# A change to a kernel

A Trainium2 kernel in raw Bass. Each change is traced through the code before it is run; then its result is given, and at the end why.

## The inputs

From the reference program:

~~~python
kernel_name = 'mk_xattn_ffn_d1_seqx_r8_5b15f4'
~~~

The reference program's inputs, by name, type and shape:

~~~text
x: float32 [8, 256, 128]
ctx_1024: float32 [8, 256, 128]
L0_xattn_igate_w: float32 [8, 384]
L0_xattn_igate_b: float32 [8]
L0_xattn_fgate_w: float32 [8, 384]
L0_xattn_fgate_b: float32 [8]
L0_xattn_norm_w: float32 [128]
L0_ffn_shared_up: float32 [2, 64, 128]
L0_ffn_shared_down: float32 [2, 128, 64]
L0_ffn_routed_up: float32 [16, 64, 128]
L0_ffn_routed_down: float32 [16, 128, 64]
L0_ffn_router_w: float32 [16, 128]
~~~

## The kernel

This version passes the check below. Parts that the changes do not touch are left out, as marked.

~~~python
from contextlib import ExitStack
import concourse.bass as bass
from concourse import mybir
P = 128
BATCH, SEQ, DIM = 8, 256, 128
HEADS, HD = 8, 16
TILES = SEQ // P
PAIRS = BATCH // 2
PTILES = 2 * TILES
PTOK = 2 * SEQ
NT = BATCH * TILES
UHEADS = HEADS // 2
VW = 32
ROWS = 2 * HEADS
LO = 32
EXPERTS, TOPK, HID = 16, 4, 64
CHUNKS = EXPERTS // 2 + 1
EPS_LN, EPS_HEAD, EPS_NORMALIZER = 1e-5, 1e-5, 1e-6
LOWEST = -3.0e38
F32 = mybir.dt.float32
F32R = mybir.dt.float32r
ALU = mybir.AluOpType
ACT = mybir.ActivationFunctionType
AX = mybir.AxisListType
CONST_PARTS = [("ident", P), ("blockmask", HEADS * VW), ("spread", 2 * P),
               ("selcol", ROWS), ("normw", DIM), ("reset", PTILES * EXPERTS), ("gwq", 2 * 48),
               ("gwk", 2 * 48), ("gwv", 2 * 48), ("gbias", 1), ("router", EXPERTS)]
CONST_AT, CONSTS = {}, 0
# ... lines 29 to 31 left out
MIN_STEP, F_STEP, G_STEP, M_STEP, SUM_STEP, NEGC_STEP, GATE_STEPS = 1, 2, 3, 4, 5, 6, 6
N_NEG, N_MAX, N_EPS, N_INV, N_SCALED, N_SUM, N_CENTRED, N_VAR, NORM_STEPS = 1, 2, 3, 4, 5, 6, 7, 8, 8
(R_SUM, R_TOP, R_INV, R_ABOVE, R_EQUAL, R_NABOVE, R_RANK, R_PLACE, R_TIES, R_CHOSEN,
 R_PROB, ROUTER_STEPS) = 1, 2, 3, 4, 5, 6, 7, 8, 9, 10, 11, 11
def build(nc, x, ctx_rows, ctx_cols, consts, up_w, down_w, out):
    with ExitStack() as stack:
        def sb(name, shape, dt=F32):
            return stack.enter_context(nc.sbuf_tensor(name, shape, dt))
        def sem(name):
            return stack.enter_context(nc.semaphore(name))
# ... lines 42 to 48 left out
        def const(name, rows=P):
            a, n = CONST_AT[name]
            return cst[0:rows, a:a + n]
        ident = const("ident")
# ... lines 53 to 75 left out
        FM = sb("FM", [ROWS, SEQ])
# ... lines 77 to 86 left out
        D = sb("D", [P, 2, UHEADS, TILES, P])
        C = sb("C", [P, 2, UHEADS, TILES, P])
# ... lines 89 to 101 left out
        y2 = sb("y2", [P, 16, HD])
        x1 = x_sb
        st2 = sb("st2", [P, PTILES, 6])
        mv2 = sb("mv2", [P, PTILES, 2])
# ... lines 106 to 108 left out
        x2hat = sb("x2hat", [P, 2, PTILES, DIM])
        x2T = sb("x2T", [P, PTOK])
        x2hi = sb("x2hi", [P, NT * P], F32R)
        x2lo = sb("x2lo", [P, NT * P], F32R)
# ... lines 113 to 130 left out
        def spare(slot):
            return kflat[:, slot * PTOK:(slot + 1) * PTOK]
        act = [spare(k) for k in range(4)]
        gact = [spare(4 + k) for k in range(4)]
        yT = [spare(8 + k) for k in range(2)]
        res = [spare(10 + k) for k in range(2)]
        gact_hi = [selflat[:, k * PTOK:(k + 1) * PTOK] for k in range(3)]
        gact_lo = [selflat[:, 3 * PTOK:4 * PTOK], Gst[:, :, :].rearrange("p i s -> p (i s)"),
                   Mst[:, :, :].rearrange("p i s -> p (i s)")]
        one1 = sb("one1", [P, 1])
        eps_head = sb("eps_head", [P, 1])
        eps_ln = sb("eps_ln", [P, 1])
        pE = stack.enter_context(nc.psum_tensor("pE", [P, UHEADS, TILES, P], F32))
        pQK = stack.enter_context(nc.psum_tensor("pQK", [P, UHEADS, TILES, P], F32))
        pH = [stack.enter_context(nc.psum_tensor(f"pH{k}", [P, 512], F32)) for k in range(2)]
        pS = stack.enter_context(nc.psum_tensor("pS", [P, 512], F32))
        pT = stack.enter_context(nc.psum_tensor("pT", [P, 512], F32))
        def spread_bank(n):
            return pQK[:, 2 * (n % 2):2 * (n % 2) + 2, :, :].rearrange("p h k s -> p (h k s)")
        def routed(n):
            g, c = divmod(n, CHUNKS)
            return g * (CHUNKS - 1) + min(c + 1, CHUNKS - 1)
        consts_loaded = sem("consts_loaded")
        weights_loaded = sem("weights_loaded")
        x_loaded = [sem(f"x_loaded{i}") for i in range(PAIRS)]
        ctx_loaded = [sem(f"ctx_loaded{i}") for i in range(PAIRS)]
        ctxT_loaded = [sem(f"ctxT_loaded{i}") for i in range(PAIRS)]
        pool_consts = sem("pool_consts")
        dve_consts = sem("dve_consts")
        vx_zeroed = sem("vx_zeroed")
        vx_ready = sem("vx_ready")
        ln1_stats = sem("ln1_stats")
        ln1_moments = sem("ln1_moments")
        ln1_logvar = sem("ln1_logvar")
        ln1_rstd = sem("ln1_rstd")
        ln1_shift = sem("ln1_shift")
        xhat_ready = sem("xhat_ready")
        xhat_half = sem("xhat_half")
        D_zeroed = sem("D_zeroed")
        split_G = sem("split_G")
        qT_in_psum = sem("qT_in_psum")
        qT_ready = sem("qT_ready")
        kmask_zeroed = [sem(f"kmask_zeroed{k}") for k in range(2)]
        kmask_loaded = [sem(f"kmask_loaded{i}") for i in range(PAIRS)]
        gates_in_psum = sem("gates_in_psum")
        gates_ready = sem("gates_ready")
        softplus_steps = sem("softplus_steps")
        gate_steps = sem("gate_steps")
        split_hi = sem("split_hi")
        split_ready = sem("split_ready")
        row_exps = sem("row_exps")
        rows_in_psum = sem("rows_in_psum")
        rows_read = sem("rows_read")
        vw_ready = sem("vw_ready")
        state_in_psum = sem("state_in_psum")
        state_ready = sem("state_ready")
        E_in_psum = sem("E_in_psum")
        QK_in_psum = sem("QK_in_psum")
        exp_done = sem("exp_done")
        D_ready = sem("D_ready")
        C_ready = sem("C_ready")
        hT_in_psum = sem("hT_in_psum")
# ... lines 193 to 227 left out
        gact_lo_ready = sem("gact_lo_ready")
        down_done = sem("down_done")
        yT_ready = sem("yT_ready")
        y_turned = sem("y_turned")
        res_ready = sem("res_ready")
        stored = [sem(f"stored{g}") for g in range(PAIRS)]
        block = stack.enter_context(nc.Block())
        UNITS = 2 * BATCH
        LAST = BATCH - 1
        NCHUNK = PAIRS * CHUNKS
        SLOTS = UNITS + NCHUNK + 3
        SPLIT_FROM, SPLIT_TO = 2, NCHUNK - 3
        LATE = 2
        LAG = 3
        CLOSING = None
        STATS2, RSTD2, SHIFT2, NORM2 = [8, 12, 16, 18], [9, 13, 16, 19], [9, 13, 17, 20], [10, 14, 17, 21]
        TURN_X2, TAKE_X2, LOGITS, DIFFS = [10, 14, 20, 24], [11, 15, 20, 25], [11, CLOSING, 21, 26], [12, CLOSING, 22, 27]
        REXP, ROUTE_A, ROUTE_B, ROUTE_C = [12, CLOSING, 28, 28], [13, 17, 29, 31], [14, 18, 30, 32], [14, 20, 30, 33]
        TURN_GATE, TAKE_GATE, LOW_GATE = [CLOSING, 23, 32, 35], [CLOSING, 23, 32, 35], [CLOSING, 24, 33, 36]
        TAKE_Y = [UNITS + CHUNKS * (g + 1) + LAG - 1 for g in range(PAIRS)]
        TAKE_Y[0] += 3
        TURN_Y = [37, 39] + [s + 2 for s in TAKE_Y[2:]]
        RESIDUAL = [s + 1 for s in TURN_Y]
        WARM_GATES = 5
        WARM_UP = 3
        HOLD = 8
        PIECES = 3
        PW = CHUNKS * P // PIECES
        down_flat = down_sb[:, :, :].rearrange("p c d -> p (c d)")
        down_hi_flat = down_hi[:, :, :].rearrange("p c d -> p (c d)")
        down_lo_flat = down_lo[:, :, :].rearrange("p c d -> p (c d)")
        def split_piece(k):
            a = slice((k % PIECES) * PW, (k % PIECES + 1) * PW)
            if k < PIECES:
                return up_sb[:, a], up_hi[:, a], up_lo[:, a]
            return down_flat[:, a], down_hi_flat[:, a], down_lo_flat[:, a]
        def down_bank(g):
            return pH[0][:, :] if g % 2 == 0 else pT[:, :]
        gates_psum = pH[1][:, 2 * P:4 * P]
        def up_bank(n):
            if n % 3 == 2:
                return pH[1][:, :]
            k = 2 * (n % 3)
            return pE[:, k:k + 2, :, :].rearrange("p h k s -> p (h k s)")
        def logits_psum(j):
            a = 2 * P if j < 2 else 0
            return (pH[1] if j < 2 else pS)[:, a:a + PTILES * EXPERTS]
        state_psum = pH[0][:, 2 * P:4 * P]
        @block.sync
        def _(sp):
            xr = x.rearrange("(i k p) d -> i p k d", k=PTILES, p=P)
            cr = ctx_rows.rearrange("(i k p) d -> i p k d", k=PTILES, p=P)
            orr = out.rearrange("(i k p) d -> i p k d", k=PTILES, p=P)
            def load_pair(i):
                t = slice(i * PTILES, (i + 1) * PTILES)
                sp.dma_start(x_sb[:, t, :], xr[i]).then_inc(x_loaded[i], 16)
                sp.dma_start(ctxT[:, i * PTOK:(i + 1) * PTOK],
                             ctx_cols[:, i * PTOK:(i + 1) * PTOK]).then_inc(ctxT_loaded[i], 16)
                sp.dma_start(ctx_sb[:, t, :], cr[i]).then_inc(ctx_loaded[i], 16)
            def load_keys(i):
                if i >= 2:
                    sp.wait_ge(QK_in_psum, 4 * (i - 1))
                for h_ in range(HEADS):
                    r = slice(h_ * HD, (h_ + 1) * HD)
                    sp.dma_start(kmask[r, i % 2, h_, :], ctx_cols[r, i * PTOK:(i + 1) * PTOK]
                                 ).then_inc(kmask_loaded[i], 16)
            load_pair(0)
            sp.wait_ge(kmask_zeroed[0], 1)
            sp.wait_ge(kmask_zeroed[1], 1)
            load_keys(0)
            load_pair(1)
            sp.wait_ge(kmask_zeroed[1], 2)
            load_keys(1)
            load_pair(2)
            sp.dma_start(up_sb[:, :], up_w).then_inc(weights_loaded, 16)
            sp.dma_start(down_sb[:, :, :], down_w).then_inc(weights_loaded, 16)
            load_pair(3)
            load_keys(2)
            load_keys(3)
            for g in range(PAIRS):
                sp.wait_ge(res_ready, g + 1)
                sp.dma_start(orr[g], res[g % 2].rearrange("p (k d) -> p k d", k=PTILES)).then_inc(stored[g], 16)
            for g in range(PAIRS):
                sp.wait_ge(stored[g], 16)
        @block.gpsimd
        def _(pool):
            def values(i):
                t = slice(i * PTILES, (i + 1) * PTILES)
                pool.wait_ge(ctx_loaded[i], 16)
                if i >= 2:
                    pool.wait_ge(hT_in_psum, 4 * (i - 1))
                nc.gpsimd.tensor_copy(vx[:, i % 2, :, :, 0:HD],
                                      ctx_sb[:, t, :].rearrange("p t (h d) -> p t h d", d=HD)).then_inc(vx_ready, 1)
            def causal(u):
                pool.wait_ge(exp_done, u + 1)
                d = D[:, u % 2, :, :, :].rearrange("p h k s -> p (h k) s")
                nc.gpsimd.affine_select(out=d, in_=d, pattern=[[0, UHEADS * TILES], [1, P]],
                                        compare_op=ALU.is_ge, fill=0.0, base=0,
                                        channel_multiplier=-1).then_inc(D_ready, 1)
            def finish(b):
                pool.wait_ge(hrstd_ready, b + 1)
                if b:
                    pool.wait_ge(x1_ready, b)
                nc.gpsimd.tensor_tensor(y1[:, :, :], hc[:, b % 2, :, :],
                                        hrstd[:, b % 2, :].unsqueeze(2).to_broadcast([P, 16, HD]),
# ... lines 333 to 338 left out
                pool.wait_ge(out_steps, 2 * b + 2)
                t = slice(2 * b, 2 * b + 2)
                nc.gpsimd.tensor_tensor(x1[:, t, :], y2[:, :, :].rearrange("p (k h) d -> p k (h d)", k=TILES),
                                        x_sb[:, t, :], ALU.add).then_inc(x1_ready, 1)
            def second_rstd_late(j):
                pool.wait_ge(ln2_moments, j + 1)
                pool.wait_ge(x2hat_ready, j)
                nc.gpsimd.tensor_scalar(logvar2[:, :], mv2[:, :, 1], EPS_LN, None, ALU.add).then_inc(ln2_late_var, 1)
                pool.wait_ge(ln2_late_var, j - LATE + 1)
                nc.gpsimd.tensor_tensor(rstd2[:, :], logvar2[:, :], power[:, :], ALU.pow
                                        ).then_inc(ln2_late_rstd, 1)
            def low_x2(j):
                cols = slice(j * PTOK, (j + 1) * PTOK)
                pool.wait_ge(x2T_ready, j + 1)
                nc.gpsimd.tensor_tensor(x2lo[:, cols], x2T[:, :], x2hi[:, cols].bitcast(F32),
                                        ALU.subtract).then_inc(x2lo_ready, 1)
            def low_weights(k):
                whole, high, low = split_piece(k)
                pool.wait_ge(weights_hi, k + 1)
                nc.gpsimd.tensor_tensor(low, whole, high.bitcast(F32), ALU.subtract).then_inc(weights_lo, 1)
            def low_gact(n):
                pool.wait_ge(gact_hi_ready, n - SPLIT_FROM + 1)
                nc.gpsimd.tensor_tensor(gact_lo[n % 3], gact[n % 4], gact_hi[n % 3].bitcast(F32),
                                        ALU.subtract).then_inc(gact_lo_ready, 1)
# ... lines 363 to 398 left out
        def _(act_e):
            def first_rstd(i):
                act_e.wait_ge(ln1_moments, i + 1)
                nc.scalar.activation(logvar1[:, :], mv1[:, i % 2, :, 1], ACT.Ln, bias=eps_ln[:, :]
                                     ).then_inc(ln1_logvar, 1)
                act_e.wait_ge(ln1_logvar, i + 1)
                if i >= 2:
                    act_e.wait_ge(ln1_shift, i - 1)
                nc.scalar.activation(rstd1[:, i % 2, :], logvar1[:, :], ACT.Exp, scale=-0.5).then_inc(ln1_rstd, 1)
            def first_norm(i):
                act_e.wait_ge(ln1_shift, i + 1)
                if i:
                    act_e.wait_ge(qT_in_psum, i)
                for k in range(PTILES if i else PTILES // 2):
                    last = nc.scalar.activation(xhat[:, k, :], x_sb[:, i * PTILES + k, :], ACT.Identity,
                                                scale=rstd1[:, i % 2, k:k + 1], bias=shift1[:, i % 2, k:k + 1])
                last.then_inc(xhat_ready, 1)
            def take_queries(i):
                act_e.wait_ge(qT_in_psum, i + 1)
                if i >= 2:
                    act_e.wait_ge(QK_in_psum, 4 * (i - 1))
                    act_e.wait_ge(rows_read, i - 1)
                nc.scalar.activation(qT[:, i % 2, :], pS[:, :], ACT.Copy, scale=HD ** -0.5).then_inc(qT_ready, 1)
            def take_gates(i):
                act_e.wait_ge(gates_in_psum, i + 1)
# ... lines 424 to 434 left out
            def high_rows(i):
                act_e.wait_ge(gate_steps, GATE_STEPS * i + G_STEP)
                if i == 0:
                    act_e.wait_ge(pool_consts, 1)
                if i >= 2:
                    act_e.wait_ge(E_in_psum, 4 * (i - 1))
                nc.scalar.activation(Gst[0:ROWS, i % 2, :], Grow[:, :], ACT.Copy).then_inc(split_hi, 1)
                act_e.wait_ge(gate_steps, GATE_STEPS * i + M_STEP)
                nc.scalar.activation(Mst[0:ROWS, i % 2, :], Mrow[:, :], ACT.Copy, scale=-1.0).then_inc(split_hi, 1)
            def row_factors(i):
                act_e.wait_ge(gate_steps, GATE_STEPS * i + NEGC_STEP)
                if i:
                    act_e.wait_ge(rows_in_psum, i)
                nc.scalar.activation(rowq[0:ROWS, 0:P], Grow[:, 0:P], ACT.Exp, bias=negc[:, :])
                nc.scalar.activation(rowq[32:32 + ROWS, :], FM[:, :], ACT.Exp, scale=-1.0)
                nc.scalar.activation(erow[:, :], Mrow[:, P:SEQ], ACT.Exp, scale=-1.0,
                                     bias=Mrow[:, P - 1:P]).then_inc(row_exps, 1)
            def decay(u):
                act_e.wait_ge(E_in_psum, u + 1)
                if u >= 2:
                    act_e.wait_ge(C_ready, u - 1)
                nc.scalar.activation(D[:, u % 2, :, :, :].rearrange("p h k s -> p (h k s)"),
                                     pE[:, :, :, :].rearrange("p h k s -> p (h k s)"), ACT.Exp).then_inc(exp_done, 1)
            def take_heads(u):
                act_e.wait_ge(hT_in_psum, u + 1)
                if u >= 2:
                    act_e.wait_ge(h_in_psum, u - 1)
                nc.scalar.activation(hT[:, u % 2, :], pH[u % 2][:, 0:TILES * P], ACT.Copy).then_inc(hT_ready, 1)
            def square_heads(b):
                act_e.wait_ge(norm_steps, NORM_STEPS * b + N_CENTRED)
                nc.scalar.activation(hsq[:, :, :], hc[:, b % 2, :, :], ACT.Square).then_inc(squared, 1)
            def head_rstd(b):
                act_e.wait_ge(norm_steps, NORM_STEPS * (b + 1))
                if b >= 2:
                    act_e.wait_ge(x1_ready, b - 1)
                nc.scalar.activation(hln[:, b % 2, :], hvar[:, b % 2, :], ACT.Ln, bias=eps_head[:, :], scale=1.0 / HD
                                     ).then_inc(rstd_steps, 1)
                act_e.wait_ge(rstd_steps, b + 1)
                nc.scalar.activation(hrstd[:, b % 2, :], hln[:, b % 2, :], ACT.Exp, scale=-0.5).then_inc(hrstd_ready, 1)
            def second_rstd(j):
                act_e.wait_ge(ln2_moments, j + 1)
                nc.scalar.activation(logvar2[:, :], mv2[:, :, 1], ACT.Ln, bias=eps_ln[:, :]).then_inc(ln2_logvar, 1)
                act_e.wait_ge(ln2_logvar, j + 1)
                nc.scalar.activation(rstd2[:, :], logvar2[:, :], ACT.Exp, scale=-0.5).then_inc(ln2_rstd, 1)
            def second_norm(j, tiles):
                act_e.wait_ge(ln2_shift, j + 1)
                for k in tiles:
                    last = nc.scalar.activation(x2hat[:, j % 2, k, :], x1[:, j * PTILES + k, :], ACT.Identity,
                                                scale=rstd2[:, k:k + 1], bias=shift2[:, k:k + 1])
                if tiles[-1] == PTILES - 1:
                    last.then_inc(x2hat_ready, 1)
            def take_x2(j):
                act_e.wait_ge(x2T_in_psum, j + 1)
                if j:
                    act_e.wait_ge(x2lo_ready, j)
                    act_e.wait_ge(logits_in_psum, j)
                nc.scalar.activation(x2T[:, :], pS[:, :], ACT.Copy)
                nc.scalar.activation(x2hi[:, j * PTOK:(j + 1) * PTOK], pS[:, :], ACT.Copy).then_inc(x2T_ready, 1)
            def router_exp(j):
                act_e.wait_ge(diff_steps, 2 * j + 2)
                if j >= 2:
                    act_e.wait_ge(gate_ready, j - 1)
                nc.scalar.activation(rexp[:, j % 2, :, :], rdif[:, j % 2, :, :], ACT.Exp).then_inc(rexp_ready, 1)
            def take_gateT(j):
                act_e.wait_ge(gate_in_psum, j + 1)
                act_e.wait_ge(pool_consts, 2)
                nc.scalar.activation(gateT[0:EXPERTS, j * PTOK:(j + 1) * PTOK], pS[0:EXPERTS, :], ACT.Copy
                                     ).then_inc(gflat_ready, 1)
            def high_weights(k):
                whole, high, _ = split_piece(k)
                nc.scalar.activation(high, whole, ACT.Copy).then_inc(weights_hi, 1)
            def gelu(n):
                act_e.wait_ge(up_in_psum, n + 1)
                if n % CHUNKS == CHUNKS - 1:
                    if n - 4 < SPLIT_FROM:
                        act_e.wait_ge(down_done, n - 3)
                    else:
                        act_e.wait_ge(gact_lo_ready, n - 4 - SPLIT_FROM + 1)
                    dst = gact[n % 4]
                else:
                    if n >= 4:
                        act_e.wait_ge(gact_ready, routed(n - 4))
                    dst = act[n % 4]
                nc.scalar.activation(dst, up_bank(n), ACT.Gelu).then_inc(gelu_ready, 1)
            def high_gact(n):
                if n % CHUNKS == CHUNKS - 1:
                    act_e.wait_ge(gelu_ready, n + 1)
                else:
                    act_e.wait_ge(gact_ready, routed(n))
                if n - 3 >= SPLIT_FROM:
                    act_e.wait_ge(down_done, n - 2)
                nc.scalar.activation(gact_hi[n % 3], gact[n % 4], ACT.Copy).then_inc(gact_hi_ready, 1)
            def take_y(g):
                act_e.wait_ge(down_done, CHUNKS * (g + 1))
                if g >= 2:
                    act_e.wait_ge(y_turned, g - 1)
                nc.scalar.activation(yT[g % 2], down_bank(g), ACT.Copy).then_inc(yT_ready, 1)
            act_e.dma_start(cst[:, :], consts).then_inc(consts_loaded, 16)
            nc.scalar.preload_act_table_set("natural_log_exp_and_others")
            act_e.wait_ge(dve_consts, 1)
            first_rstd(0)
            first_norm(0)
            take_queries(0)
            take_gates(0)
            high_rows(0)
            row_factors(0)
            decay(0)
            first_rstd(1)
            for v in range(SLOTS):
                i, r = divmod(v, 4)
                n = v - UNITS
                if v == UNITS:
                    take_heads(v - 1)
                    square_heads(LAST - 1)
                    head_rstd(LAST - 1)
                    router_exp(1)
                    take_gateT(0)
                    square_heads(LAST)
# ... lines 553 to 569 left out
                if v < UNITS and v in TAKE_X2:
                    take_x2(TAKE_X2.index(v))
                if 0 <= n < NCHUNK:
                    gelu(n)
                if v >= UNITS and v in TAKE_X2:
# ... lines 575 to 604 left out
                if v in TAKE_Y:
                    take_y(TAKE_Y.index(v))
        @block.tensor
        def _(pe):
            def turn_queries(i):
                pe.wait_ge(xhat_ready, i + 1)
                if i == 0:
                    pe.wait_ge(xhat_half, 1)
                if i:
                    pe.wait_ge(rows_read, i)
                for k in range(PTILES):
                    last = nc.tensor.transpose(pS[:, k * P:(k + 1) * P], xhat[:, k, :], ident)
                last.then_inc(qT_in_psum, 1)
            def gates(i):
# ... lines 619 to 621 left out
                for bb in range(2):
                    a = i * PTOK + bb * SEQ
                    nc.tensor.matmul(gates_psum[0:48, :], gwc[:, bb, :], ctxT[:, a:a + SEQ],
                                     start=(bb == 0), stop=False)
                pe.wait_ge(qT_ready, i + 1)
                for bb in range(2):
                    last = nc.tensor.matmul(gates_psum[0:48, :], gwq4[:, bb, :], qT[:, i % 2, bb * SEQ:(bb + 1) * SEQ],
                                            start=False, stop=(bb == 1))
                last.then_inc(gates_in_psum, 1)
            def turn_rows(i):
                pe.wait_ge(row_exps, i + 1)
                if i == 3:
                    pe.wait_ge(x2T_ready, 1)
                for bb in range(2):
                    nc.tensor.matmul(pS[:, bb * P:(bb + 1) * P], const("spread", ROWS)[:, bb * P:(bb + 1) * P],
                                     erow[:, :], start=True, stop=True)
                for k in range(TILES):
                    last = nc.tensor.transpose(pS[:, 256 + 64 * k:256 + 64 * k + 48],
                                               rowq[0:48, k * P:(k + 1) * P], ident[0:48, 0:48])
                last.then_inc(rows_in_psum, 1)
# ... lines 642 to 670 left out
            def make_state(b):
                pe.wait_ge(vw_ready, b + 1)
                if b:
                    pe.wait_ge(hT_ready, 2 * b - 1)
                nc.tensor.matmul(state_psum, ctx_sb[:, 2 * b, :],
                                 vw[:, b % 2, :, :].rearrange("p h v -> p (h v)"), start=True, stop=True
                                 ).then_inc(state_in_psum, 1)
# ... lines 678 to 699 left out
            def turn_heads(u):
                b, q = divmod(u, 2)
                pe.wait_ge(hT_ready, u + 1)
                if q == 0 and b:
                    pe.wait_ge(norm_steps, NORM_STEPS * (b - 1) + N_SCALED)
                for k in range(TILES):
                    a = k * 256 + q * P
                    last = nc.tensor.transpose(pT[:, a:a + P], hT[:, u % 2, k * P:(k + 1) * P], ident)
                last.then_inc(h_in_psum, 1)
            def turn_x2(j):
                pe.wait_ge(x2hat_ready, j + 1)
                if j == 0:
                    pe.wait_ge(qT_ready, PAIRS)
                elif j == 1:
                    pe.wait_ge(rows_read, PAIRS)
                else:
                    pe.wait_ge(gateT_ready, j - 1)
                for k in range(PTILES):
                    last = nc.tensor.transpose(pS[:, k * P:(k + 1) * P], x2hat[:, j % 2, k, :], ident)
                last.then_inc(x2T_in_psum, 1)
            def logits(j):
                pe.wait_ge(x2T_ready, j + 1)
                if j < 2:
                    pe.wait_ge(hT_ready, LOGITS[0] - 1 if j == 0 else UNITS)
                if j == 1:
                    pe.wait_ge(diff_steps, 2)
                for k in range(PTILES):
                    last = nc.tensor.matmul(logits_psum(j)[:, k * EXPERTS:(k + 1) * EXPERTS], x2T[:, k * P:(k + 1) * P],
                                            const("router"), start=True, stop=True)
                last.then_inc(logits_in_psum, 1)
            def turn_gate(j):
                pe.wait_ge(gate_ready, j + 1)
                if j == 0:
                    pe.wait_ge(x2T_ready, 2)
                elif j < PAIRS - 1:
                    pe.wait_ge(diff_steps, 2 * (j + 2))
                else:
                    pe.wait_ge(gateT_ready, j)
                for k in range(PTILES):
                    last = nc.tensor.transpose(pS[0:EXPERTS, k * P:(k + 1) * P], gate[:, k, :], ident)
                last.then_inc(gate_in_psum, 1)
            def spread_gate(n):
                g, c = divmod(n, CHUNKS)
                pe.wait_ge(gateT_ready, g + 1)
                if n < 2:
                    pe.wait_ge(C_ready, UNITS)
                else:
                    pe.wait_ge(gact_ready, routed(n - 2))
                nc.tensor.matmul(spread_bank(n), esel[:, 2 * c:2 * c + 2, :].rearrange("p e n -> p (e n)"),
                                 gateT[:, g * PTOK:(g + 1) * PTOK], start=True, stop=True).then_inc(spread_in_psum, 1)
            def up(n):
                g, c = divmod(n, CHUNKS)
                w, t = slice(c * P, (c + 1) * P), slice(g * PTOK, (g + 1) * PTOK)
                pe.wait_ge(x2lo_ready, g + 1)
                if n >= 3:
                    pe.wait_ge(gelu_ready, n - 2)
                elif n == 2:
                    pe.wait_ge(hT_ready, UNITS)
                    pe.wait_ge(diff_steps, 4)
                else:
                    pe.wait_ge(exp_done, UNITS)
                    pe.wait_ge(weights_lo, PIECES)
                nc.tensor.matmul(up_bank(n), up_hi[:, w], x2hi[:, t], start=True, stop=False)
                nc.tensor.matmul(up_bank(n), up_hi[:, w], x2lo[:, t], start=False, stop=False)
                nc.tensor.matmul(up_bank(n), up_lo[:, w], x2hi[:, t], start=False, stop=True).then_inc(up_in_psum, 1)
            def down(n):
                g, c = divmod(n, CHUNKS)
                first, final = c == 0, c == CHUNKS - 1
                bank = down_bank(g)
                split = SPLIT_FROM <= n < SPLIT_TO
                if not split:
                    if final:
                        pe.wait_ge(gelu_ready, n + 1)
                    else:
                        pe.wait_ge(gact_ready, routed(n))
                else:
                    pe.wait_ge(gact_hi_ready, n - SPLIT_FROM + 1)
                    pe.wait_ge(gact_lo_ready, n - SPLIT_FROM + 1)
                    pe.wait_ge(weights_lo, 2 * PIECES)
                if first:
                    pe.wait_ge(hT_ready, UNITS)
                    pe.wait_ge(norm_steps, NORM_STEPS * LAST + N_SCALED)
                    if g >= 2:
                        pe.wait_ge(yT_ready, g - 1)
                if not split:
                    last = nc.tensor.matmul(bank, down_sb[:, c, :], gact[n % 4], start=first, stop=final)
                else:
                    nc.tensor.matmul(bank, down_hi[:, c, :], gact_hi[n % 3], start=first, stop=False)
                    nc.tensor.matmul(bank, down_lo[:, c, :], gact_hi[n % 3], start=False, stop=False)
                    last = nc.tensor.matmul(bank, down_hi[:, c, :], gact_lo[n % 3], start=False, stop=final)
                last.then_inc(down_done, 1)
            def turn_y(g):
                pe.wait_ge(yT_ready, g + 1)
                if g:
                    pe.wait_ge(res_ready, g)
                else:
                    pe.wait_ge(gateT_ready, PAIRS)
                for k in range(PTILES):
                    last = nc.tensor.transpose(pS[:, k * P:(k + 1) * P], yT[g % 2][:, k * P:(k + 1) * P], ident)
                last.then_inc(y_turned, 1)
            pe.wait_ge(D_zeroed, 1)
            zeros = D[:, 0, 0:2, :, :].rearrange("p h k s -> p (h k s)")
            for _ in range(WARM_UP):
                nc.tensor.matmul(up_bank(0), zeros[:, 0:P], zeros, start=True, stop=True)
            pe.wait_ge(consts_loaded, 16)
            turn_queries(0)
            pe.wait_ge(dve_consts, 2)
            gates(0)
            products(0)
            for _ in range(WARM_GATES):
                nc.tensor.matmul(up_bank(0), zeros[:, 0:P], zeros, start=True, stop=True)
            exponents(0)
            turn_rows(0)
            for v in range(SLOTS):
                i, r = divmod(v, 4)
                if v + 1 < UNITS:
                    exponents(v + 1)
                if v % 2 == 0 and v < UNITS:
                    make_state(v // 2)
                if v % 2 == 1 and 3 <= v < UNITS:
                    turn_heads(v - 3)
# ... lines 821 to 840 left out
                n = v - UNITS
                if n == 0:
                    turn_heads(UNITS - 2)
                    turn_heads(UNITS - 1)
                    logits(1)
                    up(1)
                    turn_gate(0)
                    up(2)
                    spread_gate(0)
                    for _ in range(HOLD):
                        nc.tensor.matmul(pS[:, :], up_hi[:, 0:P], x2hi[:, 0:PTOK], start=True, stop=True)
                elif 0 < n < NCHUNK:
                    if n + 2 < NCHUNK:
                        up(n + 2)
                    if n % CHUNKS < CHUNKS - 1:
                        spread_gate(n)
                if n >= LAG:
                    down(n - LAG)
                if v in TURN_Y:
                    turn_y(TURN_Y.index(v))
            turn_y(PAIRS - 1)
        @block.vector
        def _(dve):
            def first_stats(i):
                dve.wait_ge(x_loaded[i], 16)
                for k in range(PTILES):
                    last = nc.vector.bn_stats(st1[:, k, :], x_sb[:, i * PTILES + k, :])
                last.then_inc(ln1_stats, 1)
                dve.wait_ge(ln1_stats, i + 1)
                if i >= 2:
                    dve.wait_ge(ln1_rstd, i - 1)
                for k in range(PTILES):
                    last = nc.vector.bn_aggr(mv1[:, i % 2, k, :], st1[:, k, :])
                last.then_inc(ln1_moments, 1)
            def first_shift(i):
                dve.wait_ge(ln1_rstd, i + 1)
                if i >= 2:
                    dve.wait_ge(xhat_ready, i - 1)
                nc.vector.scalar_tensor_tensor(out=shift1[:, i % 2, :], in0=mv1[:, i % 2, :, 0], scalar=-1.0,
                                               in1=rstd1[:, i % 2, :], op0=ALU.mult,
                                               op1=ALU.mult).then_inc(ln1_shift, 1)
            def gate_rows(i):
                base = GATE_STEPS * i
# ... lines 884 to 886 left out
                dve.wait_ge(softplus_steps, 3 * i + 3)
                nc.vector.tensor_tensor_scan(Frow[:, :], zmin[:, :], soft[:, :], 0.0, ALU.add,
                                             ALU.subtract).then_inc(gate_steps, 1)
                dve.wait_ge(gate_steps, base + F_STEP)
# ... lines 891 to 901 left out
                nc.vector.scalar_tensor_tensor(out=Mst[LO:LO + ROWS, i % 2, :], in0=Mrow[:, :], scalar=-1.0,
                                               in1=Mst[0:ROWS, i % 2, :].bitcast(F32), op0=ALU.mult,
                                               op1=ALU.subtract).then_inc(split_ready, 1)
                nc.vector.tensor_tensor(FM[:, :], Frow[:, :], Mrow[:, :], ALU.add).then_inc(gate_steps, 1)
                nc.vector.tensor_scalar(negc[:, :], Mrow[:, P - 1:P], -1.0, None, ALU.mult).then_inc(gate_steps, 1)
            def read_rows(i):
                dve.wait_ge(rows_in_psum, i + 1)
                if i >= 2:
                    dve.wait_ge(hT_in_psum, 4 * (i - 1))
                nc.vector.tensor_tensor(qdec[:, i % 2, :, :], pS[:, 0:2 * P].rearrange("p (b s) -> p b s", b=2),
                                        qT[:, i % 2, :].rearrange("p (b s) -> p b s", b=2)[:, :, P:SEQ], ALU.mult)
                nc.vector.tensor_copy(tokq[:, i % 2, :, :],
                                      pS[:, 256:384].rearrange("p (k c) -> p k c", k=TILES)[:, :, 0:48]
                                      ).then_inc(rows_read, 1)
            def weigh_values(b):
                i, bb = divmod(b, 2)
                dve.wait_ge(rows_read, i + 1)
                dve.wait_ge(vx_zeroed, 1)
                dve.wait_ge(vx_ready, i + 1)
                if b >= 2:
                    dve.wait_ge(state_in_psum, b - 1)
                w = tokq[:, i % 2, 0, bb * HEADS:(bb + 1) * HEADS].unsqueeze(2).to_broadcast([P, HEADS, VW])
                nc.vector.tensor_tensor(vw[:, b % 2, :, :], vx[:, i % 2, bb * TILES, :, :], w, ALU.mult
                                        ).then_inc(vw_ready, 1)
            def weigh(u):
                dve.wait_ge(QK_in_psum, u + 1)
                dve.wait_ge(D_ready, u + 1)
                if u >= 2:
                    dve.wait_ge(hT_in_psum, u - 1)
                flat = "p h k s -> p (h k s)"
                nc.vector.tensor_tensor(C[:, u % 2, :, :, :].rearrange(flat), pQK[:, :, :, :].rearrange(flat),
                                        D[:, u % 2, :, :, :].rearrange(flat), ALU.mult).then_inc(C_ready, 1)
            def mask_state(b):
                dve.wait_ge(state_in_psum, b + 1)
                if b >= 2:
                    dve.wait_ge(hT_in_psum, 2 * b - 2)
                nc.vector.tensor_tensor(state[:, b % 2, :], state_psum, const("blockmask"),
                                        ALU.mult).then_inc(state_ready, 1)
            def normalizers(b):
# ... lines 941 to 952 left out
                dve.wait_ge(norm_steps, base + N_MAX)
                nc.vector.tensor_scalar(nrm3[:, :], nrm2[:, :], EPS_NORMALIZER, None, ALU.add).then_inc(norm_steps, 1)
                dve.wait_ge(norm_steps, base + N_EPS)
                nc.vector.reciprocal(rinv[:, :], nrm3[:, :]).then_inc(norm_steps, 1)
            def centre_heads(b):
# ... lines 958 to 962 left out
                dve.wait_ge(norm_steps, base + N_SCALED)
                nc.vector.tensor_reduce(hsum[:, :], h[:, :, :], AX.X, ALU.add).then_inc(norm_steps, 1)
                dve.wait_ge(norm_steps, base + N_SUM)
                if b >= 2:
                    dve.wait_ge(x1_ready, b - 1)
                nc.vector.scalar_tensor_tensor(out=hc[:, b % 2, :, :],
                                               in0=hsum[:, :].unsqueeze(2).to_broadcast([P, 16, HD]),
                                               scalar=-1.0 / HD, in1=h[:, :, :], op0=ALU.mult,
                                               op1=ALU.add).then_inc(norm_steps, 1)
            def head_variance(b):
                dve.wait_ge(squared, b + 1)
                nc.vector.tensor_reduce(hvar[:, b % 2, :], hsq[:, :, :], AX.X, ALU.add).then_inc(norm_steps, 1)
            def second_stats(j):
                dve.wait_ge(x1_ready, 2 * j + 2)
                for k in range(PTILES):
                    last = nc.vector.bn_stats(st2[:, k, :], x1[:, j * PTILES + k, :])
                last.then_inc(ln2_stats, 1)
                dve.wait_ge(ln2_stats, j + 1)
                for k in range(PTILES):
                    last = nc.vector.bn_aggr(mv2[:, k, :], st2[:, k, :])
                last.then_inc(ln2_moments, 1)
            def second_shift(j):
                if j < LATE:
                    dve.wait_ge(ln2_rstd, j + 1)
                else:
                    dve.wait_ge(ln2_late_rstd, j - LATE + 1)
                if j:
                    dve.wait_ge(x2hat_ready, j)
                nc.vector.scalar_tensor_tensor(out=shift2[:, :], in0=mv2[:, :, 0], scalar=-1.0, in1=rstd2[:, :],
                                               op0=ALU.mult, op1=ALU.mult).then_inc(ln2_shift, 1)
            def router_differences(j):
                logit = logits_psum(j).rearrange("p (k e) -> p k e", k=PTILES)
                dve.wait_ge(logits_in_psum, j + 1)
                nc.vector.tensor_reduce(rmax[:, :], logit, AX.X, ALU.max).then_inc(diff_steps, 1)
                dve.wait_ge(diff_steps, 2 * j + 1)
                if j >= 2:
                    dve.wait_ge(rexp_ready, j - 1)
                nc.vector.tensor_tensor(rdif[:, j % 2, :, :], logit, rmax[:, :].unsqueeze(2).to_broadcast([P, PTILES, EXPERTS]),
                                        ALU.subtract).then_inc(diff_steps, 1)
            wide = [P, PTILES, EXPERTS]
            flat_e = "p k e -> p (k e)"
            def route_a(j):
                base = ROUTER_STEPS * j
                rx = rexp[:, j % 2, :, :]
                dve.wait_ge(rexp_ready, j + 1)
                nc.vector.tensor_reduce(rsum[:, :], rx, AX.X, ALU.add).then_inc(router_steps, 1)
                for k in range(PTILES):
                    last = nc.vector.max(top8[:, k, :], rx[:, k, :])
                last.then_inc(router_steps, 1)
                dve.wait_ge(router_steps, base + R_SUM)
                nc.vector.reciprocal(rrec[:, :], rsum[:, :]).then_inc(router_steps, 1)
            def route_b(j):
# ... lines 1015 to 1020 left out
                dve.wait_ge(router_steps, base + R_ABOVE)
                nc.vector.tensor_reduce(nabove[:, :], above[:, :, :], AX.X, ALU.add).then_inc(router_steps, 1)
                dve.wait_ge(router_steps, base + R_EQUAL)
                nc.vector.tensor_tensor_scan(rank[:, :, :].rearrange(flat_e), const("reset"),
                                             equal[:, :, :].rearrange(flat_e), 0.0, ALU.mult,
                                             ALU.add).then_inc(router_steps, 1)
                dve.wait_ge(router_steps, base + R_RANK)
                nc.vector.tensor_tensor(rank2[:, :, :], rank[:, :, :], nabove[:, :].unsqueeze(2).to_broadcast(wide),
                                        ALU.add).then_inc(router_steps, 1)
            def route_c(j):
                base = ROUTER_STEPS * j
# ... lines 1032 to 1036 left out
                dve.wait_ge(router_steps, base + R_TIES)
                nc.vector.tensor_tensor(chosen[:, :, :], above[:, :, :], ties[:, :, :], ALU.add).then_inc(router_steps, 1)
                dve.wait_ge(router_steps, base + R_CHOSEN)
                nc.vector.tensor_tensor(prob[:, :, :], chosen[:, :, :], rx, ALU.mult).then_inc(router_steps, 1)
                dve.wait_ge(router_steps, base + R_PROB)
                if j:
                    dve.wait_ge(gate_in_psum, j)
                nc.vector.tensor_tensor(gate[:, :, :], prob[:, :, :], rrec[:, :].unsqueeze(2).to_broadcast(wide),
                                        ALU.mult).then_inc(gate_ready, 1)
            def low_gate(j):
                cols = slice(j * PTOK, (j + 1) * PTOK)
                dve.wait_ge(gflat_ready, j + 1)
                nc.vector.tensor_tensor(gateT[LO:LO + EXPERTS, cols], pS[0:EXPERTS, :],
                                        gateT[0:EXPERTS, cols].bitcast(F32), ALU.subtract).then_inc(gateT_ready, 1)
            def weigh_experts(n):
                dve.wait_ge(gelu_ready, n + 1)
                dve.wait_ge(spread_in_psum, routed(n))
                if 4 <= n < SPLIT_FROM + 4:
                    dve.wait_ge(down_done, n - 3)
                elif n >= 4:
                    dve.wait_ge(gact_lo_ready, n - 4 - SPLIT_FROM + 1)
                nc.vector.tensor_tensor(gact[n % 4], spread_bank(n), act[n % 4], ALU.mult).then_inc(gact_ready, 1)
            def add_residual(g):
                dve.wait_ge(y_turned, g + 1)
                if g >= 2:
                    dve.wait_ge(stored[g - 2], 16)
                nc.vector.tensor_tensor(res[g % 2].rearrange("p (k d) -> p k d", k=PTILES),
                                        pS[:, :].rearrange("p (k d) -> p k d", k=PTILES),
                                        x1[:, g * PTILES:(g + 1) * PTILES, :], ALU.add).then_inc(res_ready, 1)
            nc.vector.memset(D[:, 0, 0:2, :, :], 0.0).then_inc(D_zeroed, 1)
            nc.vector.memset(one1[:, :], 1.0)
            nc.vector.memset(eps_head[:, :], EPS_HEAD)
            nc.vector.memset(eps_ln[:, :], EPS_LN).then_inc(dve_consts, 1)
            nc.vector.memset(kmask[:, 0, HEADS // 2:HEADS, :], 0.0).then_inc(kmask_zeroed[0], 1)
            first_stats(0)
            first_shift(0)
            for k in range(PTILES // 2, PTILES):
                last = nc.vector.tensor_scalar(xhat[:, k, :], x_sb[:, k, :], mv1[:, 0, k, 0:1], rstd1[:, 0, k:k + 1],
                                               ALU.subtract, ALU.mult)
            last.then_inc(xhat_half, 1)
            dve.wait_ge(consts_loaded, 16)
            nc.vector.tensor_tensor(gwc[:, :, :].rearrange("p b c -> p (b c)"), const("gwk"), const("gwv"), ALU.add)
            nc.vector.tensor_scalar(gwq4[:, :, :].rearrange("p b c -> p (b c)"), const("gwq"), HD ** 0.5, None,
                                    ALU.mult).then_inc(dve_consts, 1)
            nc.vector.tensor_copy(sel[:, :, :], const("selcol").unsqueeze(2).to_broadcast([P, ROWS, P]))
            nc.vector.tensor_copy(esel[:, :, :], const("selcol").unsqueeze(2).to_broadcast([P, EXPERTS, HID]))
            dve.wait_ge(pool_consts, 1)
            gate_rows(0)
            first_stats(1)
            read_rows(0)
            weigh_values(0)
            for v in range(SLOTS):
# ... lines 1089 to 1102 left out
                if v < UNITS:
                    weigh(v)
                if 0 < n < NCHUNK and n % CHUNKS < CHUNKS - 1:
                    weigh_experts(n)
                if r == 0 and i + 1 < PAIRS:
# ... lines 1108 to 1124 left out
                    if v == SHIFT2[j]:
                        second_shift(j)
                if r == 3 and i + 1 < PAIRS:
                    read_rows(i + 1)
                if v % 2 == 1 and (v + 1) // 2 < BATCH:
                    weigh_values((v + 1) // 2)
                if r == 0 and i + 2 < PAIRS:
                    first_stats(i + 2)
                for j in range(PAIRS):
                    if v == STATS2[j]:
                        second_stats(j)
                    if v == ROUTE_A[j]:
                        route_a(j)
                    if v == ROUTE_B[j]:
                        route_b(j)
                    if v == ROUTE_C[j]:
                        route_c(j)
                if v in RESIDUAL:
                    add_residual(RESIDUAL.index(v))
                if n == 0:
                    weigh_experts(n)
            add_residual(PAIRS - 1)
def kernel(x, ctx_1024, L0_xattn_igate_w, L0_xattn_igate_b, L0_xattn_fgate_w, L0_xattn_fgate_b,
           L0_xattn_norm_w, L0_ffn_shared_up, L0_ffn_shared_down, L0_ffn_routed_up, L0_ffn_routed_down,
           L0_ffn_router_w):
    import numpy as np
    import concourse.bacc as bacc
    from concourse.bass_utils import run_bass_kernel_spmd
    f32 = np.float32
    tokens = BATCH * SEQ
    x_in = np.ascontiguousarray(np.asarray(x).reshape(tokens, DIM))
    ctx_in = np.ascontiguousarray(np.asarray(ctx_1024).reshape(tokens, DIM))
    igw, fgw = np.asarray(L0_xattn_igate_w), np.asarray(L0_xattn_fgate_w)
    def gate_window(part):
        w = np.zeros((DIM, 2, 48), f32)
        for bb in range(2):
            w[:, bb, bb * HEADS:(bb + 1) * HEADS] = fgw[:, part * DIM:(part + 1) * DIM].T
            w[:, bb, 32 + bb * HEADS:32 + (bb + 1) * HEADS] = igw[:, part * DIM:(part + 1) * DIM].T
        return w.reshape(DIM, 96)
    rows = np.arange(P)
    blockmask = np.zeros((P, HEADS, VW), f32)
    blockmask[rows, rows // HD, :] = 1.0
    spread = np.zeros((P, 2, P), f32)
    selcol = np.zeros((P, ROWS), f32)
    for r in range(ROWS):
        spread[r, r // HEADS, (r % HEADS) * HD:(r % HEADS + 1) * HD] = 1.0
        selcol[r, r] = selcol[LO + r, r] = 1.0
    gbias = np.zeros((P, 1), f32)
    for bb in range(2):
        gbias[bb * HEADS:(bb + 1) * HEADS, 0] = np.asarray(L0_xattn_fgate_b)
        gbias[32 + bb * HEADS:32 + (bb + 1) * HEADS, 0] = np.asarray(L0_xattn_igate_b)
    reset = np.ones((P, PTILES, EXPERTS), f32)
    reset[:, :, 0] = 0.0
    parts = {"ident": np.eye(P, dtype=f32), "blockmask": blockmask.reshape(P, -1),
             "spread": spread.reshape(P, -1), "selcol": selcol,
             "normw": np.broadcast_to(np.asarray(L0_xattn_norm_w), (P, DIM)), "reset": reset.reshape(P, -1),
             "gwq": gate_window(0), "gwk": gate_window(1), "gwv": gate_window(2), "gbias": gbias,
             "router": np.asarray(L0_ffn_router_w).T}
    up = np.concatenate([np.asarray(L0_ffn_routed_up).reshape(-1, DIM), np.asarray(L0_ffn_shared_up).reshape(-1, DIM)])
    down = np.concatenate([np.asarray(w).transpose(0, 2, 1).reshape(-1, DIM)
                           for w in (L0_ffn_routed_down, L0_ffn_shared_down)])
    arrays = {
        "x": x_in, "ctx_rows": ctx_in, "ctx_cols": np.ascontiguousarray(ctx_in.T),
        "consts": np.concatenate([parts[name] for name, _ in CONST_PARTS], axis=1),
        "up_w": np.ascontiguousarray(up.T),
        "down_w": np.ascontiguousarray(down.reshape(CHUNKS, P, DIM).transpose(1, 0, 2)),
    }
    nc = bacc.Bacc("TRN2", target_bir_lowering=False, num_devices=1)
    args = [nc.dram_tensor(n, a.shape, mybir.dt.from_np(a.dtype), kind="ExternalInput").ap() for n, a in arrays.items()]
    out = nc.dram_tensor("out", (tokens, DIM), F32, kind="ExternalOutput").ap()
    build(nc, *args, out)
    r = run_bass_kernel_spmd(nc, [arrays], core_ids=[0])
    return r.results[0]["out"].reshape(BATCH, SEQ, DIM)
~~~

## The check

Each version is built for the chip and then run in the instruction-level simulator with its race detector on. The run must end, and the outputs must be finite and agree with the reference within bounds. A version can fail by a data race, a semaphore race, a deadlock, NaN or inf, wrong values, a read of memory that it has not written, or a refusal by the build. The simulator fills memory that was never written with NaN and refuses most reads of bytes that still belong to an earlier tile.

## Change 1, to the kernel above

~~~diff
--- before.py
+++ after.py
@@ -168,6 +168,7 @@
         xhat_half = sem("xhat_half")
         D_zeroed = sem("D_zeroed")
         split_G = sem("split_G")
+        yT_rest = sem("yT_rest")
         qT_in_psum = sem("qT_in_psum")
         qT_ready = sem("qT_ready")
         kmask_zeroed = [sem(f"kmask_zeroed{k}") for k in range(2)]
@@ -248,7 +249,7 @@
         TAKE_Y[0] += 3
         TURN_Y = [37, 39] + [s + 2 for s in TAKE_Y[2:]]
         RESIDUAL = [s + 1 for s in TURN_Y]
-        WARM_GATES = 5
+        WARM_GATES = 3
         WARM_UP = 3
         HOLD = 8
         PIECES = 3
@@ -304,11 +305,18 @@
             load_pair(3)
             load_keys(2)
             load_keys(3)
+            def store(g, tiles):
+                sp.dma_start(orr[g][:, tiles, :], res[g % 2].rearrange("p (k d) -> p k d", k=PTILES)[:, tiles, :]
+                             ).then_inc(stored[g], 16)
+            for g in range(PAIRS - 1):
+                sp.wait_ge(res_ready, g + 1)
+                store(g, slice(0, PTILES))
+            sp.wait_ge(res_ready, PAIRS)
+            store(PAIRS - 1, slice(0, PTILES // 2))
+            sp.wait_ge(res_ready, PAIRS + 1)
+            store(PAIRS - 1, slice(PTILES // 2, PTILES))
             for g in range(PAIRS):
-                sp.wait_ge(res_ready, g + 1)
-                sp.dma_start(orr[g], res[g % 2].rearrange("p (k d) -> p k d", k=PTILES)).then_inc(stored[g], 16)
-            for g in range(PAIRS):
-                sp.wait_ge(stored[g], 16)
+                sp.wait_ge(stored[g], 16 if g < PAIRS - 1 else 32)
         @block.gpsimd
         def _(pool):
             def values(i):
@@ -528,7 +536,8 @@
                 act_e.wait_ge(down_done, CHUNKS * (g + 1))
                 if g >= 2:
                     act_e.wait_ge(y_turned, g - 1)
-                nc.scalar.activation(yT[g % 2], down_bank(g), ACT.Copy).then_inc(yT_ready, 1)
+                cols = slice(0, PTOK if g < PAIRS - 1 else PTOK // 2)
+                nc.scalar.activation(yT[g % 2][:, cols], down_bank(g)[:, cols], ACT.Copy).then_inc(yT_ready, 1)
             act_e.dma_start(cst[:, :], consts).then_inc(consts_loaded, 16)
             nc.scalar.preload_act_table_set("natural_log_exp_and_others")
             act_e.wait_ge(dve_consts, 1)
@@ -794,8 +803,14 @@
                     pe.wait_ge(res_ready, g)
                 else:
                     pe.wait_ge(gateT_ready, PAIRS)
-                for k in range(PTILES):
+                for k in range(PTILES if g < PAIRS - 1 else PTILES // 2):
                     last = nc.tensor.transpose(pS[:, k * P:(k + 1) * P], yT[g % 2][:, k * P:(k + 1) * P], ident)
+                last.then_inc(y_turned, 1)
+            def turn_last_half():
+                pe.wait_ge(yT_rest, 1)
+                for k in range(PTILES // 2, PTILES):
+                    last = nc.tensor.transpose(up_bank(0)[:, k * P:(k + 1) * P],
+                                               yT[(PAIRS - 1) % 2][:, k * P:(k + 1) * P], ident)
                 last.then_inc(y_turned, 1)
             pe.wait_ge(D_zeroed, 1)
             zeros = D[:, 0, 0:2, :, :].rearrange("p h k s -> p (h k s)")
@@ -859,6 +874,7 @@
                 if v in TURN_Y:
                     turn_y(TURN_Y.index(v))
             turn_y(PAIRS - 1)
+            turn_last_half()
         @block.vector
         def _(dve):
             def first_stats(i):
@@ -1056,13 +1072,22 @@
                 elif n >= 4:
                     dve.wait_ge(gact_lo_ready, n - 4 - SPLIT_FROM + 1)
                 nc.vector.tensor_tensor(gact[n % 4], spread_bank(n), act[n % 4], ALU.mult).then_inc(gact_ready, 1)
+            def residual_part(g, bank, tiles):
+                view = "p (k d) -> p k d"
+                nc.vector.tensor_tensor(res[g % 2].rearrange(view, k=PTILES)[:, tiles, :],
+                                        bank[:, :].rearrange(view, k=PTILES)[:, tiles, :],
+                                        x1[:, g * PTILES + tiles.start:g * PTILES + tiles.stop, :], ALU.add
+                                        ).then_inc(res_ready, 1)
+            def take_last_half():
+                dve.wait_ge(down_done, NCHUNK)
+                cols = slice(PTOK // 2, PTOK)
+                nc.vector.tensor_copy(yT[(PAIRS - 1) % 2][:, cols], down_bank(PAIRS - 1)[:, cols]
+                                      ).then_inc(yT_rest, 1)
             def add_residual(g):
                 dve.wait_ge(y_turned, g + 1)
                 if g >= 2:
                     dve.wait_ge(stored[g - 2], 16)
-                nc.vector.tensor_tensor(res[g % 2].rearrange("p (k d) -> p k d", k=PTILES),
-                                        pS[:, :].rearrange("p (k d) -> p k d", k=PTILES),
-                                        x1[:, g * PTILES:(g + 1) * PTILES, :], ALU.add).then_inc(res_ready, 1)
+                residual_part(g, pS, slice(0, PTILES if g < PAIRS - 1 else PTILES // 2))
             nc.vector.memset(D[:, 0, 0:2, :, :], 0.0).then_inc(D_zeroed, 1)
             nc.vector.memset(one1[:, :], 1.0)
             nc.vector.memset(eps_head[:, :], EPS_HEAD)
@@ -1143,7 +1168,10 @@
                     add_residual(RESIDUAL.index(v))
                 if n == 0:
                     weigh_experts(n)
+            take_last_half()
             add_residual(PAIRS - 1)
+            dve.wait_ge(y_turned, PAIRS + 1)
+            residual_part(PAIRS - 1, up_bank(0), slice(PTILES // 2, PTILES))
 def kernel(x, ctx_1024, L0_xattn_igate_w, L0_xattn_igate_b, L0_xattn_fgate_w, L0_xattn_fgate_b,
            L0_xattn_norm_w, L0_ffn_shared_up, L0_ffn_shared_down, L0_ffn_routed_up, L0_ffn_routed_down,
            L0_ffn_router_w):
~~~

### Trace

1. Diff inventory.
   - A new semaphore, `yT_rest`.
   - `WARM_GATES` goes from 5 to 3: dummy matmuls into `up_bank(0)`.
   - SP: the stores of pairs 0 to 2 stay whole. Pair 3 is stored in halves at `res_ready` 4 and 5, and `stored[3]` is awaited at 32.
   - ACT: `take_y(3)` copies columns 0:256 of its bank only.
   - PE: `turn_y(3)` transposes tiles 0 and 1. `turn_last_half` transposes tiles 2 and 3 into `up_bank(0)` and raises `y_turned`.
   - DVE: `residual_part`, `take_last_half` (bank to `yT[1]`, columns 256:512), a shorter `add_residual(3)`, and a fifth residual part.

2. `WARM_GATES`. The loop issues matmuls `up_bank(0), zeros...` on PE with `start=True, stop=True` and no increment. Three instead of five change no count. `exponents(0)` follows on the same queue, and the Trainium skill's TensorE page has matmuls start and complete in program order. Its own waits are left out but unaltered. Nothing reads the dummy result.

3. Slots at the tail. UNITS = 16, CHUNKS = 9, NCHUNK = 36 and SLOTS = 55, so v runs 0 to 54. `TAKE_Y` is [30, 36, 45, 54], `TURN_Y` is [37, 39, 47, 56] and `RESIDUAL` is [38, 40, 48, 57]. In the loops PE runs turns 0 to 2 and DVE residuals 0 to 2; the last of each stands after the loop. ACT runs `take_y(3)` at v = 54. PE runs `down(35)` at v = 54, where n = 38 and LAG = 3.

4. Can the tail deadlock? `down(35)` is final and unsplit (SPLIT_TO = 33), so it needs `gelu_ready` 36, which needs nothing from the new code. It brings `down_done` to 36. ACT's `take_y(3)` needs that and `y_turned` 2, and raises `yT_ready` to 4. DVE's `take_last_half` needs `down_done` 36 and raises `yT_rest` to 1. PE's `turn_y(3)` needs `yT_ready` 4 and `res_ready` 3, both reachable, and gives `y_turned` 4. `turn_last_half` then needs `yT_rest` 1 and gives 5. DVE has copied before it waits for 4, then for 5. The chain has no cycle.

5. Do the counters stay unambiguous? `y_turned` rises only on PE, in order, 1 to 5. `res_ready` rises only on DVE, 1 to 5: residuals 0, 1, 2, the first half of 3, then the second half. SP waits 1, 2, 3, 4, 5. `yT_rest` has one increment. `stored[3]` takes two DMAs of 16, and its only wait is 32, the full total, so the partial-increment hazard of shared DMA semaphores has no wait to satisfy early. `add_residual(3)` waits `stored[1]`, which still has one DMA.

6. `yT[1]` writes. ACT writes columns 0:256 and DVE 256:512, so the bytes are disjoint. The earlier reader is `turn_y(1)`, which reads the whole of `yT[1]`. DVE's `add_residual(1)` waited `y_turned >= 2` on the same queue, and ACT waits the same in `take_y(3)`. Each half is read only after its own semaphore: `yT_ready` 4 covers tiles 0 and 1, `yT_rest` 1 tiles 2 and 3. The previous write by `take_y(1)` precedes `turn_y(1)`.

7. `up_bank(0)` reuse. It is half of `pE`: [P, 4, 2, 128] fp32 is 4 KiB, and the slice `0:2` is the first 2 KiB bank. The last writer is `up(33)` and the last reader `gelu(33)`. `turn_last_half` waits `yT_rest`, which follows `down_done` 36, and `down(35)` waited for all 36 gelus. The reader has therefore finished. Output, `yT` slice and `ident` are 128 by 128, as in the existing transposes. DVE meanwhile reads `pS` in `add_residual(3)`, another bank, and reads `up_bank(0)` only after `y_turned` 5.

8. `pS`. `turn_y(3)` writes columns 0:256 after `res_ready` 3, so residual 2 has read the bank. DVE reads tiles 0:2 only, so stale columns 256:512 are not used.

9. `res[1]` and the store. The first half is read by DMA while DVE writes columns 256:512; the bytes do not overlap. `stored[1]` closed the old store before the first new write. `orr[g][:, tiles, :]` and the result view are both [128, 2, 128]; together the two cover all four tiles of pair 3. For pair 3, `x1[:, 12:14]` and `x1[:, 14:16]` match the two tile slices.

10. Operand forms. `bank[:, :]` serves both the tensor `pS` and the view `up_bank(0)`. The DVE copy has one PSUM input and writes SBUF fp32; the residual part has one PSUM and one SBUF input. All are legal.

11. The pair left: `take_y(3)` and `take_last_half` both wait `down_done` 36, then ACT reads `down_bank(3)`, which is `pT`, columns 0:256, while DVE reads `pT` columns 256:512. Is this a conflict? Nothing orders the two. Neither writes `pT`: the last writer, `down(35)`, is before both, and no later instruction writes it. The bytes are disjoint, so no value can depend on order in a memory model. The Trainium skill's PSUM page does say that on silicon ScalarE and VectorE reads of one bank and quadrant together raise `PSUM_COLLISION`. Whether the simulator's detector counts two reads is not shown by any printed line. This stays open as the one doubt.

12. Weighing. Counts, buffer reuse, shapes and coverage all close. The riskiest new access is the pair of unordered reads of `pT`. As reads of disjoint columns after a common completed writer they leave no byte dependence, but a bank check that includes reads would report them first, as a data race. Among writes, the riskiest is `turn_last_half` into `up_bank(0)`, closed by `pe.wait_ge(yT_rest, 1)` through `down_done` 36. The forecast is a pass, with a bank conflict as the rival.

Verdict before the run: it passes the check (chance of passing: 62 in 100).

### Result

The version failed with a data race.

~~~text
PsumBankConflict: PSUM bank conflict (core 0): Activation READ(pT) and the earlier DVE READ(pT) both use PSUM bank 7, partitions 0-31, and nothing orders them: the earlier instruction is DVE instruction #327 and engine Activation is only synchronized with DVE instructions through #326.
Prior Instruction I-2889 : DVE TensorCopy wait:S[down_done]>=36 out=[dt.float32@kmask_set+4864:[[8192, 128], [1, 256]]] in=[dt.float32@pT_set+256:[[512, 128], [1, 256]]]  update:S[yT_rest]++1
Current Instruction I-879 : ACT Activation wait:S[y_turned]>=2 out=[dt.float32@kmask_set+4608:[[8192, 128], [1, 256]]] in=[dt.float32@pT_set:[[512, 128], [1, 256]], 0, 1, 0] func=ActivationFunctionType.Copy  update:S[yT_ready]++1
~~~

## Trying a fix

Step 11 found it: DVE I-2889, the `take_last_half` copy, and ACT I-879, in `take_y(3)`, both read `pT`, bank 7, here partitions 0-31. ACT is synchronized through DVE #326, the copy is #327. One must wait for the other; `yT_ready` already marks ACT's read.

~~~diff
--- before.py
+++ after.py
@@ -1081,4 +1081,5 @@
             def take_last_half():
                 dve.wait_ge(down_done, NCHUNK)
+                dve.wait_ge(yT_ready, PAIRS)
                 cols = slice(PTOK // 2, PTOK)
                 nc.vector.tensor_copy(yT[(PAIRS - 1) % 2][:, cols], down_bank(PAIRS - 1)[:, cols]
~~~

`yT_ready` reaches `PAIRS` only when `take_y(3)` completes, so DVE reads `pT` afterwards. ACT needs only `down_done` 36 and `y_turned` 2 there, neither of which depends on the new wait, so no cycle forms. `turn_y(3)` writes `pS` and `turn_last_half` writes `up_bank(0)`, in other banks than `pT`. The halved stores and `stored[3]` at 32 were perhaps hidden behind the first fault, but their counts close. Chance of passing: 93 in 100.

The patched version passed the check.

The run confirms that the added `dve.wait_ge(yT_ready, PAIRS)` closes the bank conflict and that no second fault stood behind it in the check; the patched version was not run on a chip. The patch cures the fault with one wait. It gives up the overlap of the two `pT` copies, while the halved turns, residual parts and stores stay. Since `take_y(3)` itself waits for `down_done` 36, the older wait is now redundant.

## Why change 1 failed

The deciding rule is the one that the Trainium skill's PSUM page gives: accesses of two engines to one bank and quadrant need an order between them, reads against reads and disjoint columns included. Before the change one ACT copy in `take_y(3)` took the whole bank, so the tail had no second reader.

A chip is at risk too: the page measured such overlapping reads raising `PSUM_COLLISION`, status 1004, with mostly wrong data.

The trace in hindsight. Step 11 reached the right pair, noted that "Nothing orders the two", and cited the collision rule, but left it as "the one doubt". Step 12 then let "no byte dependence" outweigh that rule and kept the bank conflict as a rival to its forecast of a pass. Disjoint bytes clear the two `yT[1]` writes in SBUF; in PSUM the hazard between two engines goes by bank and quadrant. The waits that settle it were printed, so the forecast should have been a failure by a data race.

Step 7 had treated `pS` and `up_bank(0)` as separate banks, correctly. Step 6 stopped at the disjoint `yT[1]` destination; the shared source bank came up only in step 11.

The other counts hold: `y_turned` to 5, `res_ready` to 5, `stored[3]` to 32.

To carry over. When a change lets two of TensorE, ScalarE and VectorE access one PSUM bank, for instance by dividing its evacuation, look for a wait or a chain of waits that orders the two accesses in each shared quadrant, even if both only read and their columns are disjoint.
